# A change to a kernel

A Trainium2 kernel in Tile. Each change is traced through the code before it is run; then its result is given, and at the end why.

## The inputs

From the reference program:

~~~python
kernel_name = 'mk_prb_d1_jaxref_r8_60bc6a'
_drawn_inputs = setup_inputs
def setup_inputs(seed: int=0):
    np.random.seed(seed)
    _w = jnp.asarray
    def _L0_attn_setup():
        import jax, jax.numpy as jnp
        import numpy as np
        H = 16
        D = 128
        key = jax.random.key(seed)
        k1, k2, k3 = jax.random.split(key, 3)
        B, S, dim = (2, 256, 256)
        x = jax.random.normal(k1, (B, S, dim), dtype=jnp.float32)
        Wqkv = jax.random.normal(k2, ((H + 2 * H) * D, dim), dtype=jnp.float32) * 0.02
        Wout = jax.random.normal(k3, (dim, H * D), dtype=jnp.float32) * 0.02
        return {'x': x, 'Wqkv': Wqkv, 'Wout': Wout}
    _L0_attn_in = _L0_attn_setup()
    def _L0_ffn_setup():
        import jax, jax.numpy as jnp
        import numpy as np
        EPS = 1e-08
        def _quantize(w):
            gamma = jnp.mean(jnp.abs(w))
            return jnp.clip(jnp.round(w / (gamma + EPS)), -1.0, 1.0)
        def _bitlinear(x, w):
            return jnp.matmul(x, _quantize(w).T)
        key = jax.random.key(seed)
        k1, k2, k3, k4 = jax.random.split(key, 4)
        d, h = (256, 704)
        x = jax.random.normal(k1, (4, 256, d), dtype=jnp.float32)
        w1 = jax.random.normal(k2, (h, d), dtype=jnp.float32)
        w2 = jax.random.normal(k3, (h, d), dtype=jnp.float32)
        w3 = jax.random.normal(k4, (d, h), dtype=jnp.float32)
        return {'x': x, 'w1': w1, 'w2': w2, 'w3': w3}
    _L0_ffn_in = _L0_ffn_setup()
    _d = {'L0_attn_x': _L0_attn_in['x'], 'L0_attn_Wqkv': _L0_attn_in['Wqkv'], 'L0_attn_Wout': _L0_attn_in['Wout'], 'L0_ffn_w1': _L0_ffn_in['w1'], 'L0_ffn_w2': _L0_ffn_in['w2'], 'L0_ffn_w3': _L0_ffn_in['w3']}
    _x0 = _d['L0_attn_x']
    _d['L0_attn_x'] = jax.random.normal(jax.random.fold_in(jax.random.key(seed), 1), (1, 2048, 256), dtype=_x0.dtype)
    del _x0
    return _d
def setup_inputs(seed=0):
    import zlib
    import numpy as np
    out = dict(_drawn_inputs(seed))
    spreads = {}
    factors = {'L0_attn_Wqkv': 8.0, 'L0_attn_Wout': 8.0}
    for name, (base, spread) in spreads.items():
        noise = np.random.default_rng([zlib.crc32(name.encode()), seed]).standard_normal(out[name].shape)
        drawn = base * np.exp(spread * noise) if base else spread * noise
        out[name] = jnp.asarray(drawn.astype(out[name].dtype))
    for name, factor in factors.items():
        out[name] = (out[name] * factor).astype(out[name].dtype)
    return out
~~~

## The kernel

This version passes the check below.

~~~python
from contextlib import ExitStack
import concourse.bass as bass
import concourse.tile as tile
from concourse import mybir
from concourse.masks import make_identity
from concourse._compat import with_exitstack
F32 = mybir.dt.float32
AF = mybir.ActivationFunctionType
ALU = mybir.AluOpType
AX = mybir.AxisListType
LN_EPS = 1e-05
Q_EPS = 1e-08
@with_exitstack
def layernorm_attention_bitffn_kernel(
    ctx: ExitStack,
    tc: tile.TileContext,
    x: bass.AP,
    wqkvT: bass.AP,
    woutT: bass.AP,
    w1T: bass.AP,
    w2T: bass.AP,
    w3T: bass.AP,
    out: bass.AP,
):
    nc = tc.nc
    P = 128
    S, DM = x.shape
    FF = w1T.shape[1]
    D = P
    HD = woutT.shape[0]
    H = HD // D
    KC = DM // P
    QB = 512
    NB = S // QB
    TB = QB // P
    NKT = S // P
    KQ = NKT // TB
    HALF = S // 2
    FC = -(-FF // P)
    G = 2
    SCALE = D ** -0.5
    LEAD = TB + 2
    const = ctx.enter_context(tc.tile_pool(name="const", bufs=1))
    wpool = ctx.enter_context(tc.tile_pool(name="wpool", bufs=1))
    kvpool = ctx.enter_context(tc.tile_pool(name="kvpool", bufs=2))
    small = ctx.enter_context(tc.tile_pool(name="small", bufs=4))
    ps_s = ctx.enter_context(tc.tile_pool(name="ps_s", bufs=3, space=bass.MemoryType.PSUM))
    ps_av = ctx.enter_context(tc.tile_pool(name="ps_av", bufs=1, space=bass.MemoryType.PSUM))
    ps_m = ctx.enter_context(tc.tile_pool(name="ps_m", bufs=1, space=bass.MemoryType.PSUM))
    ident = const.tile([P, P], F32, tag="ident", name="ident")
    make_identity(nc, ident)
    ys = [const.tile([P, TB, DM], F32, tag=f"y{c}", name=f"y{c}") for c in range(NB)]
    xnT = const.tile([P, KC, S], F32, tag="xnT", name="xnT")
    for c in range(NB):
        nc.sync.dma_start(
            ys[c], x[c * QB : (c + 1) * QB, :].rearrange("(t p) d -> p t d", p=P)
        )
    weights = {}
    lead_in = True
    def load_weights(g: int, what: str):
        if what == "o":
            w = wpool.tile([P, G, DM], F32, tag="wo", name=f"wo{g}", bufs=2)
            src = woutT[g * G * D : (g + 1) * G * D, :].rearrange("(h p) e -> p h e", p=P)
        else:
            w = wpool.tile([P, KC, G * D], F32, tag=f"w{what}", name=f"w{what}{g}")
            lo = "qkv".index(what) * HD + g * G * D
            src = wqkvT[:, lo : lo + G * D].rearrange("(c p) e -> p c e", p=P)
        nc.sync.dma_start(w, src)
        weights[g, what] = w
    banks = []
    def bank(shape, name: str):
        pool, tag = ((ps_m, "m"), (ps_av, "av"))[len(banks) % 2] if lead_in else (ps_m, "m")
        banks.append(name)
        return pool.tile(shape, F32, tag=tag, name=name)
    kTs, qTs, vs = {}, {}, {}
    xnT_k = xnT.rearrange("p d (k j r) -> p d j k r", j=P // 32, r=32)
    def k_piece(h: int, c: int):
        if c == 0:
            kTs[h] = kvpool.tile([P, S], F32, tag="kT", name=f"kT{h}")
        w = weights[h // G, "k"]
        pm = bank([P, QB], f"pk{h}_{c}")
        for d in range(KC):
            nc.tensor.matmul(
                pm, w[:, d, bass.ts(h % G, D)], xnT_k[:, d, c],
                start=(d == 0), stop=(d == KC - 1),
            )
        nc.scalar.copy(kTs[h][:, bass.ts(c, QB)], pm)
    def q_piece(h: int, c: int):
        w = weights[h // G, "q"]
        pm = bank([P, QB], f"pq{h}_{c}")
        for d in range(KC):
            nc.tensor.matmul(
                pm, w[:, d, bass.ts(h % G, D)], xnT[:, d, bass.ts(c, QB)],
                start=(d == 0), stop=(d == KC - 1),
            )
        qT = kvpool.tile([P, QB], F32, tag="qT", name=f"qT{h}_{c}", bufs=NB + 1)
        nc.scalar.activation(qT, pm, AF.Copy, scale=SCALE)
        qTs[h, c] = qT
    NV = NKT // 2
    def v_piece(g: int, i: int):
        w = weights[g, "v"]
        pm = bank([P, 2, G * D], f"pv{g}_{i}")
        for j in range(2):
            for d in range(KC):
                nc.tensor.matmul(
                    pm[:, j, :], xnT[:, d, bass.ts(2 * i + j, P)], w[:, d, :],
                    start=(d == 0), stop=(d == KC - 1),
                )
        v = kvpool.tile([P, 2, G * D], F32, tag="v", name=f"v{g}_{i}", bufs=2 * NV)
        nc.scalar.copy(v, pm)
        vs[g, i] = v
    with tc.tile_pool(name="ffn", bufs=2) as fp, tc.tile_pool(name="ffw", bufs=1) as fw:
        w1s = fw.tile([P, KC, FF], F32, tag="w1", name="w1s")
        w2s = fw.tile([P, KC, FF], F32, tag="w2", name="w2s")
        w3s = fw.tile([P, FC, DM], F32, tag="w3", name="w3s")
        whole = FF // P
        rest = FF - whole * P
        for what in "vkqo":
            load_weights(0, what)
        nc.sync.dma_start(w1s, w1T.rearrange("(c p) f -> p c f", p=P))
        nc.sync.dma_start(w2s, w2T.rearrange("(c p) f -> p c f", p=P))
        if rest:
            nc.gpsimd.memset(w3s[:, whole, :], 0.0)
        nc.sync.dma_start(
            w3s[:, :whole, :], w3T[: whole * P, :].rearrange("(c p) e -> p c e", p=P)
        )
        if rest:
            nc.sync.dma_start(w3s[:rest, whole, :], w3T[whole * P :, :])
        for c in range(NB):
            y = ys[c]
            mv = small.tile([P, TB, 2], F32, tag="mv", name=f"mv{c}")
            for t in range(TB):
                st = small.tile([P, 6], F32, tag="st", name=f"st{c}_{t}")
                nc.vector.bn_stats(st, y[:, t, :])
                nc.vector.bn_aggr(mv[:, t, :], st)
            ve = small.tile([P, TB], F32, tag="ve", name=f"ve{c}")
            nc.vector.tensor_scalar(ve, mv[:, :, 1], LN_EPS, None, ALU.add)
            sd = small.tile([P, TB], F32, tag="sd", name=f"sd{c}")
            nc.scalar.activation(sd, ve, AF.Sqrt)
            r0 = small.tile([P, TB], F32, tag="r0", name=f"r0{c}")
            nc.vector.reciprocal(r0, sd)
            e0 = small.tile([P, TB], F32, tag="e0", name=f"e0{c}")
            nc.vector.tensor_tensor(e0, r0, r0, ALU.mult)
            nc.vector.tensor_tensor(e0, e0, ve, ALU.mult)
            nc.vector.tensor_scalar(e0, e0, -0.5, 1.5, ALU.mult, ALU.add)
            rstd = small.tile([P, TB], F32, tag="rstd", name=f"rstd{c}")
            nc.vector.tensor_tensor(rstd, r0, e0, ALU.mult)
            xn = fp.tile([P, TB, DM], F32, tag="xn", name=f"xn{c}")
            for t in range(TB):
                nc.vector.tensor_scalar(
                    xn[:, t, :], y[:, t, :], mv[:, t, 0:1], rstd[:, t : t + 1],
                    ALU.subtract, ALU.mult,
                )
            for d in range(KC):
                pt = ps_s.tile([P, 2, QB], F32, tag="s", name=f"pxn{c}_{d}")
                for t in range(TB):
                    nc.tensor.transpose(pt[:, 0, bass.ts(t, P)], xn[:, t, bass.ts(d, P)], ident)
                nc.scalar.copy(xnT[:, d, bass.ts(c, QB)], pt[:, 0])
        asum = fw.tile([P, 3], F32, tag="asum", name="asum")
        for i, w in enumerate((w1s, w2s, w3s)):
            nc.vector.tensor_reduce(
                asum[:, i : i + 1], w.rearrange("p c f -> p (c f)"), AX.X, ALU.add,
                apply_absolute_value=True,
            )
        ones = fw.tile([P, P], F32, tag="ones", name="ones")
        nc.gpsimd.memset(ones, 1.0)
        pg = ps_m.tile([P, QB], F32, tag="m", name="pg")
        nc.tensor.matmul(pg[:, :3], ones, asum, start=True, stop=True)
        pos = fw.tile([P, 3], F32, tag="pos", name="pos")
        neg = fw.tile([P, 3], F32, tag="neg", name="neg")
        nc.vector.tensor_scalar(
            pos, pg[:, :3], 0.5 / (FF * DM), 0.5 * Q_EPS, ALU.mult, ALU.add
        )
        nc.vector.tensor_scalar(neg, pos, -1.0, None, ALU.mult)
        for i, w in enumerate((w1s, w2s, w3s)):
            wf = w.rearrange("p c f -> p (c f)")
            low = fp.tile([P, FC * DM], F32, tag="low", name=f"low{i}", bufs=1)
            lo = low[:, : wf.shape[1]]
            nc.vector.tensor_scalar(lo, wf, neg[:, i : i + 1], None, ALU.is_lt)
            nc.vector.scalar_tensor_tensor(
                wf, wf, pos[:, i : i + 1], lo, ALU.is_gt, ALU.subtract
            )
        for c in range(NB):
            k_piece(0, c)
        q_piece(0, 0)
        for c in range(NB):
            hid = fp.tile([P, FC, QB], F32, tag="hid", name=f"hid{c}")
            for f in range(FC):
                m = min(P, FF - f * P)
                ph = ps_s.tile([P, 2, QB], F32, tag="s", name=f"ph{c}_{f}")
                for j, w in enumerate((w1s, w2s)):
                    for d in range(KC):
                        nc.tensor.matmul(
                            ph[:m, j, :], w[:, d, f * P : f * P + m], xnT[:, d, bass.ts(c, QB)],
                            start=(d == 0), stop=(d == KC - 1),
                        )
                sg = fp.tile([P, QB], F32, tag="sg", name=f"sg{c}_{f}")
                nc.scalar.activation(sg[:m], ph[:m, 0, :], AF.Sigmoid)
                nc.vector.tensor_tensor(hid[:m, f, :], sg[:m], ph[:m, 1, :], ALU.mult)
            for u in range(TB // 2):
                po = (ps_m, ps_av)[u % 2].tile(
                    [P, 2, DM], F32, tag=("m", "av")[u % 2], name=f"pf{c}_{u}"
                )
                for j in range(2):
                    t = 2 * u + j
                    for f in range(FC):
                        m = min(P, FF - f * P)
                        nc.tensor.matmul(
                            po[:, j, :], hid[:m, f, bass.ts(t, P)], w3s[:m, f, :],
                            start=(f == 0), stop=(f == FC - 1),
                        )
                nc.vector.tensor_tensor(
                    ys[c][:, 2 * u : 2 * u + 2, :], po, ys[c][:, 2 * u : 2 * u + 2, :], ALU.add
                )
    ppool = ctx.enter_context(tc.tile_pool(name="ppool", bufs=2))
    apool = ctx.enter_context(tc.tile_pool(name="apool", bufs=2))
    NQ = P // 32
    SP_DMAS = 10
    blocks = [(h, b) for h in range(H) for b in range(NB)]
    sums, rinvs, oTs, parts, pTs, avs = {}, {}, {}, {}, {}, {}
    def scores(v: int):
        n, t = divmod(v, TB)
        h, b = blocks[n]
        halves, ps = [], []
        mx = small.tile([P, 2], F32, tag="mx", name=f"mx{v}")
        for i in range(2):
            s = ps_s.tile([P, HALF], F32, tag="s", name=f"s{v}_{i}")
            for j in range(HALF // QB):
                nc.tensor.matmul(
                    s[:, bass.ts(j, QB)], qTs[h, b][:, bass.ts(t, P)],
                    kTs[h][:, i * HALF + j * QB : i * HALF + (j + 1) * QB],
                    start=True, stop=True,
                )
            nc.vector.tensor_reduce(mx[:, i : i + 1], s, AX.X, ALU.max)
            halves.append(s)
        nm = small.tile([P, 1], F32, tag="nm", name=f"nm{v}")
        nc.vector.tensor_reduce(nm, mx, AX.X, ALU.max, negate=True)
        if t == 0:
            sums[n] = small.tile([P, TB, 2], F32, tag="sum", name=f"sum{n}")
        part = ppool.tile([P, NQ, S // NQ], F32, tag="part", name=f"part{v}", bufs=3)
        for i, s in enumerate(halves):
            p = ppool.tile([P, HALF], F32, tag="p", name=f"p{v}_{i}", bufs=3)
            nc.scalar.activation(
                p, s, AF.Exp, bias=nm, accum_out=sums[n][:, t, i : i + 1],
            )
            ps.append(p)
        parts[v] = ps, part
    def exchanged(v: int):
        ps, part = parts[v]
        for j in range(NQ):
            for g in range(NQ):
                (nc.scalar if NQ * j + g >= SP_DMAS else nc.sync).dma_start(
                    part[bass.ts(j, 32), g, :],
                    ps[j // 2][bass.ts(g, 32), bass.ts(j % 2, S // NQ)],
                )
    def inverses(n: int):
        ri = small.tile([P, TB], F32, tag="ri", name=f"ri{n}")
        nc.vector.tensor_tensor(ri, sums[n][:, :, 0], sums[n][:, :, 1], ALU.add)
        nc.vector.reciprocal(ri, ri)
        rinvs[n] = ri
    def transposed(v: int):
        n, t = divmod(v, TB)
        if t == 0:
            pTs[n] = apool.tile([P, TB, NQ, S // NQ], F32, tag="pT", name=f"pT{n}")
        part = parts.pop(v)[1]
        for g in range(0, NQ, 2):
            nc.vector.transpose(pTs[n][:, t, g : g + 2], part[:, g : g + 2])
    def weighted(n: int, k: int):
        h, b = blocks[n]
        if k == 0:
            avs[n] = ps_av.tile([P, QB], F32, tag="av", name=f"av{n}")
        nc.tensor.matmul(
            avs[n], vs[h // G, k // 2][:, k % 2, bass.ts(h % G, D)],
            pTs[n].rearrange("p t g (k q) -> p (t g) k q", q=32)[:, :, k, :],
            start=(k == 0), stop=(k == NKT - 1),
        )
        if k == NKT - 1:
            oT = apool.tile([P, QB], F32, tag="oT", name=f"oT{n}", bufs=1)
            nc.scalar.copy(oT, avs.pop(n))
            oTs[n] = oT
    def projected(n: int, u: int):
        h, b = blocks[n]
        pm = ps_m.tile([P, 2, DM], F32, tag="m", name=f"po{n}_{u}")
        for j in range(2):
            nc.tensor.matmul(
                pm[:, j, :], oTs[n][:, bass.ts(2 * u + j, P)], weights[h // G, "o"][:, h % G, :],
                start=True, stop=True,
            )
        for j in range(2):
            t = 2 * u + j
            nc.vector.scalar_tensor_tensor(
                ys[b][:, t, :], pm[:, j, :], rinvs[n][:, t : t + 1], ys[b][:, t, :],
                ALU.mult, ALU.add,
            )
        if u == TB // 2 - 1 and h == H - 1:
            nc.sync.dma_start(
                out[b * QB : (b + 1) * QB, :].rearrange("(t p) d -> p t d", p=P), ys[b]
            )
    NBK = len(blocks)
    GB = G * NB
    before = {1: [("q", 1)], 2: [("v", 2)], 5: [("v", 7)]}
    after = {
        0: [("v", 0)], 1: [("v", 1)], 2: [("v", 3), ("v", 4)], 3: [("v", 5), ("v", 6)],
        4: [("q", 2)], 5: [("q", 3)],
    }
    def first_pieces(todo):
        for what, i in todo:
            (q_piece if what == "q" else v_piece)(0, i)
    warm = small.tile([P, 1], F32, tag="warm", name="warm")
    with tc.manual_schedule():
        nc.scalar.activation(warm, ident[:, 0:1], AF.Exp)
        for u in range(-LEAD, NBK * TB):
            n, t = divmod(u, TB)
            v = u + LEAD
            lead_in = u < 0
            if lead_in:
                first_pieces(before.get(v, ()))
            if v < NBK * TB:
                scores(v)
                h, b = blocks[v // TB]
            if lead_in:
                first_pieces(after[v])
                if v == LEAD - 1 and H > G:
                    load_weights(1, "v")
            elif t == 0:
                if n // GB + 1 < H // G:
                    v_piece(n // GB + 1, n % GB)
            elif t == 1:
                if n:
                    inverses(n - 1)
                    projected(n - 1, 0)
                if n % GB == GB - 1 and n // GB + 2 < H // G:
                    load_weights(n // GB + 2, "v")
            elif t == 2:
                if n % GB == 1 and n // GB + 1 < H // G:
                    load_weights(n // GB + 1, "o")
            if v < NBK * TB and h + 1 < H:
                if v % TB == 0:
                    k_piece(h + 1, b)
                elif v % TB == 1:
                    q_piece(h + 1, b)
                if h % G == 0 and b == NB - 1 and h // G + 1 < H // G:
                    if v % TB == 2:
                        load_weights(h // G + 1, "k")
                    elif v % TB == 3:
                        load_weights(h // G + 1, "q")
            if v < NBK * TB:
                exchanged(v)
            if u >= 0:
                for k in range(t * KQ, (t + 1) * KQ):
                    weighted(n, k)
            if v > 1 and v - 2 < NBK * TB:
                transposed(v - 2)
            if u >= 0 and t == 1 and n:
                projected(n - 1, 1)
        inverses(NBK - 1)
        for u in range(TB // 2):
            projected(NBK - 1, u)
def kernel(**inputs):
    import numpy as _np
    import concourse.bacc as _bacc
    import concourse.tile as _tile
    from concourse import mybir as _mybir
    from concourse.bass_utils import run_bass_kernel_spmd as _run
    x = _np.asarray(inputs["L0_attn_x"])
    laid = {
        "x": x.reshape(x.shape[1:]),
        "wqkvT": _np.asarray(inputs["L0_attn_Wqkv"]).T,
        "woutT": _np.asarray(inputs["L0_attn_Wout"]).T,
        "w1T": _np.asarray(inputs["L0_ffn_w1"]).T,
        "w2T": _np.asarray(inputs["L0_ffn_w2"]).T,
        "w3T": _np.asarray(inputs["L0_ffn_w3"]).T,
    }
    nc = _bacc.Bacc("TRN2", target_bir_lowering=False, num_devices=1)
    arrays, args = {}, []
    for name, a in laid.items():
        a = _np.ascontiguousarray(a)
        arrays[f"in_{name}_dram"] = a
        args.append(
            nc.dram_tensor(
                f"in_{name}_dram", a.shape, _mybir.dt.from_np(a.dtype), kind="ExternalInput"
            ).ap()
        )
    args.append(
        nc.dram_tensor(
            "out_0_dram", laid["x"].shape, _mybir.dt.from_np(x.dtype), kind="ExternalOutput"
        ).ap()
    )
    with _tile.TileContext(nc) as tc:
        layernorm_attention_bitffn_kernel(tc, *args)
    r = _run(nc, [arrays], core_ids=[0])
    return r.results[0]["out_0_dram"].reshape(x.shape)
~~~

## The check

Each version is built for the chip and then run in the instruction-level simulator with its race detector on. The run must end, and the outputs must be finite and agree with the reference within bounds. A version can fail by a data race, a semaphore race, a deadlock, NaN or inf, wrong values, a read of memory that it has not written, or a refusal by the build. The simulator fills memory that was never written with NaN and refuses most reads of bytes that still belong to an earlier tile. Tile gives a tile its slot at its first write; tiles of one tag take their slots in the order in which the code first writes them, while other ready work may be reordered; a deadlock over slots is found when the kernel is built. The race detector takes semaphore waits and drains, with what follows from them, as order. Queue order serves between TensorE's matmuls and transposes, except in the row-tile case below; on another engine it does not order a compute instruction's write after an earlier compute instruction's read, whatever the distance. It also counts as data races, when nothing orders them, two engines on one PSUM bank and 32-partition quadrant, reads included; two matmuls from different row tiles of one tiling mode into one bank and quadrant; and two Pool instructions in which different Q7 cores both read or both write the same 16 partitions, the cores being counted from each operand's start partition. A wait on an engine's compute instruction covers its earlier compute instructions. Most reads of SBUF or PSUM bytes last written under another tensor's name are refused, padding included.

## Change 1, to the kernel above

~~~diff
--- before.py
+++ after.py
@@ -5,6 +5,7 @@
 from concourse.masks import make_identity
 from concourse._compat import with_exitstack
 F32 = mybir.dt.float32
+F32R = mybir.dt.float32r
 AF = mybir.ActivationFunctionType
 ALU = mybir.AluOpType
 AX = mybir.AxisListType
@@ -51,10 +52,6 @@
     make_identity(nc, ident)
     ys = [const.tile([P, TB, DM], F32, tag=f"y{c}", name=f"y{c}") for c in range(NB)]
     xnT = const.tile([P, KC, S], F32, tag="xnT", name="xnT")
-    for c in range(NB):
-        nc.sync.dma_start(
-            ys[c], x[c * QB : (c + 1) * QB, :].rearrange("(t p) d -> p t d", p=P)
-        )
     weights = {}
     lead_in = True
     def load_weights(g: int, what: str):
@@ -109,113 +106,187 @@
         v = kvpool.tile([P, 2, G * D], F32, tag="v", name=f"v{g}_{i}", bufs=2 * NV)
         nc.scalar.copy(v, pm)
         vs[g, i] = v
-    with tc.tile_pool(name="ffn", bufs=2) as fp, tc.tile_pool(name="ffw", bufs=1) as fw:
-        w1s = fw.tile([P, KC, FF], F32, tag="w1", name="w1s")
-        w2s = fw.tile([P, KC, FF], F32, tag="w2", name="w2s")
-        w3s = fw.tile([P, FC, DM], F32, tag="w3", name="w3s")
+    ppool = ctx.enter_context(tc.tile_pool(name="ppool", bufs=2))
+    front = ExitStack()
+    fw = front.enter_context(tc.tile_pool(name="ffw", bufs=1))
+    def loads(fraw):
+        def load_x(c: int, lo: int, hi: int, queue):
+            queue.dma_start(
+                ys[c][:, lo:hi],
+                x[c * QB + lo * P : c * QB + hi * P, :].rearrange("(t p) d -> p t d", p=P),
+            )
+        load_x(0, 0, 1, nc.sync)
+        load_x(0, 1, 2, nc.scalar)
+        load_x(0, 2, TB, nc.sync)
+        load_x(1, 0, TB, nc.scalar)
+        for what in "qv":
+            load_weights(0, what)
+        load_x(2, 0, TB, nc.sync)
+        load_x(3, 0, TB, nc.sync)
+        raw = []
+        for i, (src, cols) in enumerate(((w1T, FF), (w2T, FF))):
+            w = fraw.tile([P, KC, FF], F32, tag=f"w{i}", name=f"w{i}s")
+            nc.sync.dma_start(w, src.rearrange("(c p) f -> p c f", p=P))
+            raw.append(w)
+        w = fraw.tile([P, FC, DM], F32, tag="w2", name="w2s")
         whole = FF // P
         rest = FF - whole * P
-        for what in "vkqo":
-            load_weights(0, what)
-        nc.sync.dma_start(w1s, w1T.rearrange("(c p) f -> p c f", p=P))
-        nc.sync.dma_start(w2s, w2T.rearrange("(c p) f -> p c f", p=P))
         if rest:
-            nc.gpsimd.memset(w3s[:, whole, :], 0.0)
+            nc.gpsimd.memset(w[:, whole, :], 0.0)
         nc.sync.dma_start(
-            w3s[:, :whole, :], w3T[: whole * P, :].rearrange("(c p) e -> p c e", p=P)
+            w[:, :whole, :], w3T[: whole * P, :].rearrange("(c p) e -> p c e", p=P)
         )
         if rest:
-            nc.sync.dma_start(w3s[:rest, whole, :], w3T[whole * P :, :])
-        for c in range(NB):
-            y = ys[c]
-            mv = small.tile([P, TB, 2], F32, tag="mv", name=f"mv{c}")
+            nc.sync.dma_start(w[:rest, whole, :], w3T[whole * P :, :])
+        raw.append(w)
+        for what in "ko":
+            load_weights(0, what)
+        return raw
+    def normalized(fraw, c: int):
+        y = ys[c]
+        mv = small.tile([P, TB, 2], F32, tag="mv", name=f"mv{c}")
+        for t in range(TB):
+            st = small.tile([P, 6], F32, tag="st", name=f"st{c}_{t}")
+            nc.vector.bn_stats(st, y[:, t, :])
+            nc.vector.bn_aggr(mv[:, t, :], st)
+        ve = small.tile([P, TB], F32, tag="ve", name=f"ve{c}")
+        nc.vector.tensor_scalar(ve, mv[:, :, 1], LN_EPS, None, ALU.add)
+        sd = small.tile([P, TB], F32, tag="sd", name=f"sd{c}")
+        nc.scalar.activation(sd, ve, AF.Sqrt)
+        r0 = small.tile([P, TB], F32, tag="r0", name=f"r0{c}")
+        nc.vector.reciprocal(r0, sd)
+        e0 = small.tile([P, TB], F32, tag="e0", name=f"e0{c}")
+        nc.vector.tensor_tensor(e0, r0, r0, ALU.mult)
+        nc.vector.tensor_tensor(e0, e0, ve, ALU.mult)
+        nc.vector.tensor_scalar(e0, e0, -0.5, 1.5, ALU.mult, ALU.add)
+        rstd = small.tile([P, TB], F32, tag="rstd", name=f"rstd{c}")
+        nc.vector.tensor_tensor(rstd, r0, e0, ALU.mult)
+        xn = fraw.tile([P, TB, DM], F32, tag="xn", name=f"xn{c}", bufs=2)
+        for t in range(TB):
+            nc.vector.tensor_scalar(
+                xn[:, t, :], y[:, t, :], mv[:, t, 0:1], rstd[:, t : t + 1],
+                ALU.subtract, ALU.mult,
+            )
+        return xn
+    def turned(xn, c: int):
+        pt = ps_s.tile([P, KC, QB], F32, tag="s", name=f"pxn{c}")
+        for d in range(KC):
             for t in range(TB):
-                st = small.tile([P, 6], F32, tag="st", name=f"st{c}_{t}")
-                nc.vector.bn_stats(st, y[:, t, :])
-                nc.vector.bn_aggr(mv[:, t, :], st)
-            ve = small.tile([P, TB], F32, tag="ve", name=f"ve{c}")
-            nc.vector.tensor_scalar(ve, mv[:, :, 1], LN_EPS, None, ALU.add)
-            sd = small.tile([P, TB], F32, tag="sd", name=f"sd{c}")
-            nc.scalar.activation(sd, ve, AF.Sqrt)
-            r0 = small.tile([P, TB], F32, tag="r0", name=f"r0{c}")
-            nc.vector.reciprocal(r0, sd)
-            e0 = small.tile([P, TB], F32, tag="e0", name=f"e0{c}")
-            nc.vector.tensor_tensor(e0, r0, r0, ALU.mult)
-            nc.vector.tensor_tensor(e0, e0, ve, ALU.mult)
-            nc.vector.tensor_scalar(e0, e0, -0.5, 1.5, ALU.mult, ALU.add)
-            rstd = small.tile([P, TB], F32, tag="rstd", name=f"rstd{c}")
-            nc.vector.tensor_tensor(rstd, r0, e0, ALU.mult)
-            xn = fp.tile([P, TB, DM], F32, tag="xn", name=f"xn{c}")
-            for t in range(TB):
-                nc.vector.tensor_scalar(
-                    xn[:, t, :], y[:, t, :], mv[:, t, 0:1], rstd[:, t : t + 1],
-                    ALU.subtract, ALU.mult,
-                )
-            for d in range(KC):
-                pt = ps_s.tile([P, 2, QB], F32, tag="s", name=f"pxn{c}_{d}")
-                for t in range(TB):
-                    nc.tensor.transpose(pt[:, 0, bass.ts(t, P)], xn[:, t, bass.ts(d, P)], ident)
-                nc.scalar.copy(xnT[:, d, bass.ts(c, QB)], pt[:, 0])
-        asum = fw.tile([P, 3], F32, tag="asum", name="asum")
-        for i, w in enumerate((w1s, w2s, w3s)):
-            nc.vector.tensor_reduce(
-                asum[:, i : i + 1], w.rearrange("p c f -> p (c f)"), AX.X, ALU.add,
-                apply_absolute_value=True,
-            )
-        ones = fw.tile([P, P], F32, tag="ones", name="ones")
-        nc.gpsimd.memset(ones, 1.0)
-        pg = ps_m.tile([P, QB], F32, tag="m", name="pg")
-        nc.tensor.matmul(pg[:, :3], ones, asum, start=True, stop=True)
-        pos = fw.tile([P, 3], F32, tag="pos", name="pos")
-        neg = fw.tile([P, 3], F32, tag="neg", name="neg")
+                nc.tensor.transpose(pt[:, d, bass.ts(t, P)], xn[:, t, bass.ts(d, P)], ident)
+        nc.scalar.copy(xnT[:, :, bass.ts(c, QB)], pt)
+    ones = fw.tile([P, P], F32, tag="ones", name="ones")
+    quantized, pgs = {}, []
+    def magnitude(fraw, i: int, w):
+        wf = w.rearrange("p c f -> p (c f)")
+        low = fraw.tile([P, FC * DM], mybir.dt.bfloat16, tag="abs", name=f"abs{i}")
+        asum = fraw.tile([P, 1], F32, tag=f"asum{i}", name=f"asum{i}")
+        nc.scalar.activation(low[:, : wf.shape[1]], wf, AF.Abs, accum_out=asum)
+        if i == 0:
+            pgs.append(ps_s.tile([P, 2, QB], F32, tag="s", name="pg"))
+        pg = pgs[0][:, 0, i : i + 1]
+        nc.tensor.matmul(pg, ones, asum, start=True, stop=True)
+        pos = fraw.tile([P, 1], F32, tag=f"pos{i}", name=f"pos{i}")
+        neg = fraw.tile([P, 1], F32, tag=f"neg{i}", name=f"neg{i}")
+        return wf, pg, pos, neg
+    def quantize(fraw, i: int, w, wf, pg, pos, neg):
         nc.vector.tensor_scalar(
-            pos, pg[:, :3], 0.5 / (FF * DM), 0.5 * Q_EPS, ALU.mult, ALU.add
+            pos, pg, 0.5 / (FF * DM), 0.5 * Q_EPS, ALU.mult, ALU.add
         )
         nc.vector.tensor_scalar(neg, pos, -1.0, None, ALU.mult)
-        for i, w in enumerate((w1s, w2s, w3s)):
-            wf = w.rearrange("p c f -> p (c f)")
-            low = fp.tile([P, FC * DM], F32, tag="low", name=f"low{i}", bufs=1)
-            lo = low[:, : wf.shape[1]]
-            nc.vector.tensor_scalar(lo, wf, neg[:, i : i + 1], None, ALU.is_lt)
-            nc.vector.scalar_tensor_tensor(
-                wf, wf, pos[:, i : i + 1], lo, ALU.is_gt, ALU.subtract
-            )
+        low = fraw.tile([P, FC * DM], F32, tag="low", name=f"low{i}")
+        lo = low[:, : wf.shape[1]]
+        wq = fw.tile(list(w.shape), F32R, tag=f"w{i}q", name=f"w{i}q")
+        nc.vector.tensor_scalar(lo, wf, neg, None, ALU.is_lt)
+        nc.vector.scalar_tensor_tensor(
+            wq.rearrange("p c f -> p (c f)"), wf, pos, lo, ALU.is_gt, ALU.subtract
+        )
+        quantized[i] = wq
+    xs, hids, yTs = {}, {}, {}
+    def halved(high, low, full):
+        nc.scalar.copy(high, full)
+        nc.vector.tensor_tensor(low, full, high, ALU.subtract)
+    def halved_x(c: int):
+        xs[c] = [
+            fw.tile([P, KC, QB], F32R, tag=f"x{i}", name=f"x{i}{c}", bufs=2) for i in "hl"
+        ]
+        halved(xs[c][0], xs[c][1], xnT[:, :, bass.ts(c, QB)])
+    def hidden(fp, c: int, f: int):
+        m = min(P, FF - f * P)
+        ph = ps_s.tile([P, 2, QB], F32, tag="s", name=f"ph{c}_{f}")
+        todo = [(d, i) for i in (1, 0) for d in range(KC)]
+        for j in range(2):
+            for d, i in todo:
+                nc.tensor.matmul(
+                    ph[:m, j, :], quantized[j][:, d, f * P : f * P + m], xs[c][i][:, d],
+                    start=((d, i) == todo[0]), stop=((d, i) == todo[-1]),
+                )
+        sg = fp.tile([P, QB], F32, tag="sg", name=f"sg{c}_{f}", bufs=2)
+        nc.scalar.activation(sg[:m], ph[:m, 0, :], AF.Sigmoid)
+        nc.vector.tensor_tensor(sg[:m], sg[:m], ph[:m, 1, :], ALU.mult)
+        hid = [fp.tile([P, QB], F32R, tag=f"hid{i}", name=f"hid{i}{c}_{f}", bufs=4) for i in "hl"]
+        halved(hid[0][:m], hid[1][:m], sg[:m])
+        hids[c, f] = hid
+    def summed(fp, c: int, f: int):
+        m = min(P, FF - f * P)
+        if f == 0:
+            yTs[c] = [
+                (ps_m, ps_av)[e].tile([P, QB], F32, tag=("m", "av")[e], name=f"pf{c}_{e}")
+                for e in range(DM // P)
+            ]
+        hid = hids.pop((c, f))
+        for e in range(DM // P):
+            for i in (1, 0):
+                nc.tensor.matmul(
+                    yTs[c][e], quantized[2][:m, f, bass.ts(e, P)], hid[i][:m],
+                    start=(f == 0 and i == 1), stop=(f == FC - 1 and i == 0),
+                )
+        if f == FC - 1:
+            yT = fp.tile([P, DM // P, QB], F32, tag="yT", name=f"yT{c}", bufs=1)
+            for e in range(DM // P):
+                nc.scalar.copy(yT[:, e], yTs[c][e])
+            yTs[c] = yT
+    def added(c: int):
+        yT = yTs.pop(c)
+        pt = ps_s.tile([P, 2, QB], F32, tag="s", name=f"pyt{c}")
+        ptv = pt.rearrange("p a (b e) -> p (a b) e", e=DM)
+        for t in range(TB):
+            for e in range(DM // P):
+                nc.tensor.transpose(
+                    ptv[:, t, bass.ts(e, P)], yT[:, e, bass.ts(t, P)], ident
+                )
+        nc.vector.tensor_tensor(ys[c], ptv, ys[c], ALU.add)
+    with tc.manual_schedule():
+        nc.gpsimd.memset(ones, 1.0)
+        with tc.tile_pool(name="fraw", bufs=1) as fraw:
+            raw = loads(fraw)
+            xns = {c: normalized(fraw, c) for c in range(2)}
+            sums_of = {}
+            for c in range(NB):
+                turned(xns.pop(c), c)
+                q_piece(0, c)
+                v_piece(0, 2 * c)
+                if c < len(raw):
+                    sums_of[c] = magnitude(fraw, c, raw[c])
+                if c + 2 < NB:
+                    xns[c + 2] = normalized(fraw, c + 2)
+            for i, w in enumerate(raw):
+                quantize(fraw, i, w, *sums_of[i])
+                if i == 0:
+                    halved_x(0)
         for c in range(NB):
             k_piece(0, c)
-        q_piece(0, 0)
-        for c in range(NB):
-            hid = fp.tile([P, FC, QB], F32, tag="hid", name=f"hid{c}")
-            for f in range(FC):
-                m = min(P, FF - f * P)
-                ph = ps_s.tile([P, 2, QB], F32, tag="s", name=f"ph{c}_{f}")
-                for j, w in enumerate((w1s, w2s)):
-                    for d in range(KC):
-                        nc.tensor.matmul(
-                            ph[:m, j, :], w[:, d, f * P : f * P + m], xnT[:, d, bass.ts(c, QB)],
-                            start=(d == 0), stop=(d == KC - 1),
-                        )
-                sg = fp.tile([P, QB], F32, tag="sg", name=f"sg{c}_{f}")
-                nc.scalar.activation(sg[:m], ph[:m, 0, :], AF.Sigmoid)
-                nc.vector.tensor_tensor(hid[:m, f, :], sg[:m], ph[:m, 1, :], ALU.mult)
-            for u in range(TB // 2):
-                po = (ps_m, ps_av)[u % 2].tile(
-                    [P, 2, DM], F32, tag=("m", "av")[u % 2], name=f"pf{c}_{u}"
-                )
-                for j in range(2):
-                    t = 2 * u + j
-                    for f in range(FC):
-                        m = min(P, FF - f * P)
-                        nc.tensor.matmul(
-                            po[:, j, :], hid[:m, f, bass.ts(t, P)], w3s[:m, f, :],
-                            start=(f == 0), stop=(f == FC - 1),
-                        )
-                nc.vector.tensor_tensor(
-                    ys[c][:, 2 * u : 2 * u + 2, :], po, ys[c][:, 2 * u : 2 * u + 2, :], ALU.add
-                )
-    ppool = ctx.enter_context(tc.tile_pool(name="ppool", bufs=2))
-    apool = ctx.enter_context(tc.tile_pool(name="apool", bufs=2))
+        fp = front.enter_context(tc.tile_pool(name="ffn", bufs=2))
+        chunks = [(c, f) for c in range(NB) for f in range(FC)]
+        for i, (c, f) in enumerate(chunks):
+            hidden(fp, c, f)
+            if f == 2 and c + 1 < NB:
+                halved_x(c + 1)
+            if i > 1:
+                summed(fp, *chunks[i - 2])
+            if f == 3 and c:
+                added(c - 1)
     NQ = P // 32
-    SP_DMAS = 10
+    SP_DMAS = 11
     blocks = [(h, b) for h in range(H) for b in range(NB)]
     sums, rinvs, oTs, parts, pTs, avs = {}, {}, {}, {}, {}, {}
     def scores(v: int):
@@ -298,29 +369,30 @@
             )
     NBK = len(blocks)
     GB = G * NB
-    before = {1: [("q", 1)], 2: [("v", 2)], 5: [("v", 7)]}
-    after = {
-        0: [("v", 0)], 1: [("v", 1)], 2: [("v", 3), ("v", 4)], 3: [("v", 5), ("v", 6)],
-        4: [("q", 2)], 5: [("q", 3)],
+    first = {
+        1: [("v", 0, 1), ("v", 0, 3)], 2: [("v", 0, 5), ("v", 0, 7)],
+        3: [("k", 1, 0), ("k", 1, 1)], 4: [("k", 1, 2), ("q", 1, 0)], 5: [("k", 1, 3), ("q", 1, 1)],
     }
-    def first_pieces(todo):
-        for what, i in todo:
-            (q_piece if what == "q" else v_piece)(0, i)
-    warm = small.tile([P, 1], F32, tag="warm", name="warm")
+    made = {p for todo in first.values() for p in todo}
     with tc.manual_schedule():
-        nc.scalar.activation(warm, ident[:, 0:1], AF.Exp)
         for u in range(-LEAD, NBK * TB):
             n, t = divmod(u, TB)
             v = u + LEAD
             lead_in = u < 0
-            if lead_in:
-                first_pieces(before.get(v, ()))
             if v < NBK * TB:
                 scores(v)
                 h, b = blocks[v // TB]
             if lead_in:
-                first_pieces(after[v])
-                if v == LEAD - 1 and H > G:
+                for what, hg, i in first.get(v, ()):
+                    {"q": q_piece, "k": k_piece, "v": v_piece}[what](hg, i)
+                if v == 0:
+                    for c, f in chunks[-2:]:
+                        summed(fp, c, f)
+                elif v == 1:
+                    added(NB - 1)
+                    front.close()
+                    apool = ctx.enter_context(tc.tile_pool(name="apool", bufs=2))
+                elif v == 3 and H > G:
                     load_weights(1, "v")
             elif t == 0:
                 if n // GB + 1 < H // G:
@@ -335,9 +407,9 @@
                 if n % GB == 1 and n // GB + 1 < H // G:
                     load_weights(n // GB + 1, "o")
             if v < NBK * TB and h + 1 < H:
-                if v % TB == 0:
+                if v % TB == 0 and ("k", h + 1, b) not in made:
                     k_piece(h + 1, b)
-                elif v % TB == 1:
+                elif v % TB == 1 and ("q", h + 1, b) not in made:
                     q_piece(h + 1, b)
                 if h % G == 0 and b == NB - 1 and h // G + 1 < H // G:
                     if v % TB == 2:
~~~

### Trace

1. The hunks in order.
 - A dtype name `F32R` is added.
 - The x loads move into `loads`, split over the sync and scalar queues.
 - The front is rewritten into helpers. `ppool` opens early, `ffw` goes on an ExitStack, and `fraw` holds the raw weights.
 - Abs sums move to ScalarE and one `pg` tile on tag `s`. Quantized weights go to `w0q..w2q` in F32R, and x and hid are split into high and low F32R parts.
 - The FFN output is made transposed in `pf` (tags `m`, `av`) and turned back through tag `s`.
 - `SP_DMAS` goes from 10 to 11.
 - The lead-in tables change. `made` skips pieces already built, `front.close()` and `apool` come at v=1, and `warm` goes.

2. Shapes: S=2048, DM=256, FF=704, KC=2, QB=512, NB=4, TB=4, FC=6, LEAD=6, H=16. PSUM tag `s` is 4 KiB × 3 = 6 banks, plus `m` and `av` with one bank each, which makes 8, as before.

3. Is every byte of `ys` loaded? Chunk 0 arrives as `[0:1]`, `[1:2]`, `[2:4]`, and chunks 1 to 3 arrive whole. `w2s` gets the memset of chunk 5, then chunks 0..4 and 64 rows of chunk 5. `wf` is therefore fully written before Abs reads 1536 columns.

4. Does SBUF fit at the deepest point, with `fraw` open?
 - const: 512+16384+16384 = 33280.
 - wpool: 6144+4096 = 10240.
 - kvpool: 16384+10240+32768 = 59392.
 - small: 11 tags × 4 × 32 = 1408 if each is rounded to 32 bytes.
 - ppool: 24576+12288 = 36864.
 - ffw: 512+5632+5632+6144 + 16384 = 34304.
 - fraw: 17408 raw, 8192 xn, 3072 abs, 6144 low, 9 × 32 = 288, in all 35104.
 - The total is 210592 against about 208 KiB, so about 2,200 bytes remain. The Trainium skill (SBUF) gives about 208 KiB usable after the descriptor scratch. The fit is narrow but holds. With `ffn` (24576) in place of `fraw` the total is 200064.

5. Can `pg` block tag `s`? First writes run pxn0, pg, pxn1, pxn2, pxn3, then ph. `pg` stays live until `quantize(2)`. The pxn tiles are each freed by their own ScalarE copy, so two slots keep turning. Slots come from a free pool, so pxn3 need not take pg's slot; a strictly rotating allocator would have made it wait on a later read. On the stated allocation this closes.

6. Do the three `pg` matmuls damage one another? Each has `start=True` on one column of one bank. The Trainium skill (PSUM) states that the first matmul clears bits, not data, over the bank. Nothing accumulates afterwards, so columns 0 and 1 survive. VectorE reads them from the same tile, ordered by tile dependencies.

7. Is gamma unchanged? `accum_out=asum` is F32 although the elementwise output is bf16. The page on activation tables says that the accumulator adds fp32 results, and the bf16 `abs` tile is never read. `pos` uses the same constants, and `is_gt` minus `is_lt` gives exactly -1, 0 and 1, which lose nothing in F32R.

8. Are F32R operands consistent? In `hidden`, `quantized[j]` and `xs[c][i]` are both F32R. In `summed`, `quantized[2]` and `hid[i]` are both F32R. Each is written under that dtype by ScalarE or VectorE. Low is `full - high`, so the rounding of high is restored by the second product. The Trainium skill does not state how F32R rounds; with high plus low the sum stays near fp32.

9. Accumulation in `hidden`: the order is (0,low), (1,low), (0,high), (1,high), with start on the first and stop on the last. j=0 and j=1 lie in separate banks. For f=5, m=64, and only `[:64]` is written and read. In `summed`, start falls at f=0 low and stop at f=5 high; e=0 is on `m` and e=1 on `av`. The last K is 64, starting at partition 0, and TensorE completes matmuls in program order.

10. Who uses `m` and `av` while `pf` is open? All `k_piece(0,c)` come before the chunks. At v=0, `first` has no entry and ("k",1,0) is in `made`, so no `bank()` call falls between (3,3) and (3,5). Between chunks, summed(c-1,5) runs at (c,1) and copies both banks out before summed(c,0) at (c,2) writes the new `pf`. The single slots suffice.

11. FFN buffers. hid: at chunk i the live ones are i, i-1, i-2, with 4 slots. xs: chunk c+1 is written at f=2 over c-1, last read at (c-1,5). yT: one slot, written at (c+1,1) and read by `added(c)` at (c+1,3). The last is written at v=0 and added at v=1, ahead of `front.close()`.

12. Does the turn-back index correctly? `yTs[c][e]` holds features e by tokens. Each transpose puts token block t at `ptv[:, t, e*128..]`. ptv merges two banks into 4 × 256, so t=0,1 lie in bank 0 and t=2,3 in bank 1. The add matches `ys[c]`.

13. Lead-in tables. v pieces 0,2,4,6 come in the front (columns 512c to 512c+255, just turned); 1,3 come at v=1 and 5,7 at v=2. `weighted(0,·)` starts at v=6, and `load_weights(1,"v")` at v=3 follows the last reader. k(1,0..3) run at v=3 to 5 with group 0's k weights, replaced only at v=14.

14. qT slots: q(0,0..3) fill four and q(1,0) the fifth. q(1,1) at v=5 takes q(0,0)'s, last read by scores(3). q(1,2) at v=9 follows scores(7), and q(1,3) at v=13 follows scores(11). kT1 takes the second slot, and kT2 at v=16 follows scores(15). No slot waits on later code.

15. `apool` is bound at v=1 and first used by `transposed(0)` at v=2. Its bytes overlie ffw, whose readers are all earlier in code. `pT` is written in full before `weighted`. Pools close in stack order: ffn, then ffw.

16. Bank conflicts: Sigmoid reads bank 0 of `ph` while TensorE may write bank 1, and VectorE reads bank 1. The `pt` copy spans two banks after all transposes. Tile orders same-bank accesses within a tile. `SP_DMAS` only moves one DMA between queues, its waits remaining per tile.

17. Nothing traced fails. The riskiest new access is the long-lived `pg` in tag `s`, closed by its two siblings' release through `nc.scalar.copy(xnT[:, :, bass.ts(c, QB)], pt)`. Next come the about 2,200 bytes of SBUF slack and the F32R operands at the build. The forecast is a pass.

Verdict before the run: it passes the check (chance of passing: 77 in 100).

### Result

The version passed the check.

## Why change 1 passed

A near version deadlocked:

~~~text
DeadlockException: Deadlock detected!
Tile pv0_2_255 (needed by I-256, InstMatmult from kernel.py::102) is waiting for a slot of tag 'm' of pool 'ps_m' (bufs=1); all of that tag's slots are held by pg0_206.
If the tiles on a line above must be live at the same time, raise bufs= for their tag or give some of them another tag.
  line 459, in kernel: with _tile.TileContext(nc) as tc:
~~~

From that version to this one:

~~~diff
--- before.py
+++ after.py
@@ -176,5 +176,5 @@
         nc.scalar.copy(xnT[:, :, bass.ts(c, QB)], pt)
     ones = fw.tile([P, P], F32, tag="ones", name="ones")
-    quantized = {}
+    quantized, pgs = {}, []
     def magnitude(fraw, i: int, w):
         wf = w.rearrange("p c f -> p (c f)")
@@ -182,6 +182,8 @@
         asum = fraw.tile([P, 1], F32, tag=f"asum{i}", name=f"asum{i}")
         nc.scalar.activation(low[:, : wf.shape[1]], wf, AF.Abs, accum_out=asum)
-        pg = bank([P, QB], f"pg{i}")
-        nc.tensor.matmul(pg[:, :1], ones, asum, start=True, stop=True)
+        if i == 0:
+            pgs.append(ps_s.tile([P, 2, QB], F32, tag="s", name="pg"))
+        pg = pgs[0][:, 0, i : i + 1]
+        nc.tensor.matmul(pg, ones, asum, start=True, stop=True)
         pos = fraw.tile([P, 1], F32, tag=f"pos{i}", name=f"pos{i}")
         neg = fraw.tile([P, 1], F32, tag=f"neg{i}", name=f"neg{i}")
@@ -189,5 +191,5 @@
     def quantize(fraw, i: int, w, wf, pg, pos, neg):
         nc.vector.tensor_scalar(
-            pos, pg[:, :1], 0.5 / (FF * DM), 0.5 * Q_EPS, ALU.mult, ALU.add
+            pos, pg, 0.5 / (FF * DM), 0.5 * Q_EPS, ALU.mult, ALU.add
         )
         nc.vector.tensor_scalar(neg, pos, -1.0, None, ALU.mult)
~~~

The easiest place to break is the life of the Abs-sum results. `sums_of[c] = magnitude(...)` fills a PSUM column inside the loop over `c`, but its reader, the first `tensor_scalar` of `quantize`, stands after that loop.

In the near version each result came from `bank(...)`, which alternates `m` and `av`. The count runs pq0_0 on `m`, pv0_0 on `av`, pg0 on `m`, pq0_1 on `av`, pv0_2 on `m`. Tag `m` has one slot, and pg0 keeps it until `quantize(0)`. The message says so: `pv0_2_255` waits for tag `m`, held by `pg0_206`. Under `tc.manual_schedule()` the release comes too late because the reader stands later in the code on VectorE, behind `normalized(3)`, whose Sqrt stands on ScalarE behind the copy of `pv0_2`.

This version creates one tile with `pgs.append(ps_s.tile([P, 2, QB], F32, tag="s", name="pg"))`. The three results share its first bank at columns `i : i + 1`. Tag `s` has three slots. `pg` holds one until `quantize(2)`, and each `pxn` tile frees its slot through its copy into `xnT`. The first `ph` comes after the last `quantize`. The `m` and `av` tiles that remain in that loop are each released by a ScalarE copy within their own piece.

The rule, from the code and the message, is that a held one-slot tag admits no second tile before the holder's last reader.

On a chip. No chip run of this version is shown, and a pass in the simulator leaves that open.

The trace in hindsight. The forecast was right. Step 5 decided it: "`pg` stays live until `quantize(2)`" is true, and with three slots two remain for pxn1, pxn2 and pxn3. Step 5 said that "a strictly rotating allocator" would have made pxn3 wait for the slot of `pg`. The pass, with the slots taken from a free pool, settles that no such wait arises. The pass also settles the two doubts of step 17: the build accepted the F32R operands and the SBUF total, whose recount gives 210592 and about 2,200 bytes spare. Step 6 holds: start clears bits, not the data in the earlier columns.

To carry over. When a PSUM result is read only after a loop that keeps drawing tiles, count the slots of its tag from its first write to its last reader in code order. Where the engine order is fixed, as under `tc.manual_schedule()`, a tag with one slot cannot also serve later pieces of that loop if the reader stands behind work that waits for them.
